# A change to a kernel

A Trainium2 kernel in Tile for eight cores. Each change is traced through the code before it is run; then its result is given, and at the end why.

## The inputs

From the reference program:

~~~python
kernel_name = 'mk_adj_resnorm_d4_adj_r2_62e921'
~~~

The reference program's inputs, by name, type and shape, before any split over the cores:

~~~text
x: bfloat16 [64, 128, 128]
adj: bfloat16 [64, 128, 128]
L0_gnn_Wq: bfloat16 [128, 128]
L0_gnn_Wk: bfloat16 [128, 128]
L0_gnn_Wv: bfloat16 [128, 128]
L1_gnn_W_l: bfloat16 [128, 128]
L1_gnn_W_r: bfloat16 [128, 128]
L1_gnn_w_attn: bfloat16 [16]
L2_gnn_W1: bfloat16 [256, 128]
L2_gnn_b1: bfloat16 [128]
L2_gnn_W2: bfloat16 [128, 128]
L2_gnn_b2: bfloat16 [128]
L2_gnn_gamma: bfloat16 [128]
L2_gnn_beta: bfloat16 [128]
L3_gnn_weight: bfloat16 [128, 128]
L3_gnn_bias: bfloat16 [128]
~~~

## The kernel

This version passes the check below.

~~~python
import numpy as np
import concourse.bass as bass
from concourse import mybir
from concourse.kernels.custom_comms.mesh import tile_mesh_allgather_device
FP32 = mybir.dt.float32
BF16 = mybir.dt.bfloat16
FP16 = mybir.dt.float16
AF = mybir.ActivationFunctionType
ALU = mybir.AluOpType
AX = mybir.AxisListType
G = 8
P = 128
NCH = 10
E = NCH * P
PIECES = [(0, 512), (512, 512), (1024, 256)]
BIG = -1.0e30
EPS = 1e-5
SLOPE = 0.2
def input_shard_spec():
    ax = ("core_a", "core_b", "hbm")
    return {"x": (ax, None, None), "adj": (ax, None, None)}
def kernel(tc, ins, outs):
    nc = tc.nc
    out = outs[0]
    nc.scalar.preload_act_table_set("natural_log_exp_and_others")
    with (
        tc.sbuf_pool(name="const", bufs=1) as cp,
        tc.sbuf_pool(name="keep", bufs=1) as kp,
        tc.psum_pool(name="psz", bufs=3) as psz,
        tc.psum_pool(name="psc", bufs=3) as psc,
        tc.psum_pool(name="psm", bufs=2) as psm,
    ):
      x4 = kp.tile([P, G, P], BF16, name="x4")
      with tc.sbuf_pool(name="work", bufs=2) as wp, tc.sbuf_pool(name="big", bufs=1) as bp, tc.sbuf_pool(name="w3", bufs=3) as w3, tc.sbuf_pool(name="w4", bufs=4) as w4:
        X = kp.tile([P, G, P], BF16, name="X")
        A = kp.tile([P, G, P], BF16, name="A")
        adj = ins["adj"].rearrange("g i j -> i g j")
        xin = ins["x"].rearrange("g n h -> n g h")
        nc.sync.dma_start(out=A[:, 0:4, :], in_=adj[:, 0:4, :])
        nc.scalar.dma_start(out=X[:, 0:4, :], in_=xin[:, 0:4, :])
        nc.sync.dma_start(out=A[:, 4:8, :], in_=adj[:, 4:8, :])
        nc.scalar.dma_start(out=X[:, 4:8, :], in_=xin[:, 4:8, :])
        def load(name, shape, src, eng):
            t = cp.tile(shape, BF16, name=name)
            eng.dma_start(out=t[:], in_=src)
            return t
        Wq = load("Wq", [P, P], ins["L0_gnn_Wq"][:, :], nc.sync)
        Wk = load("Wk", [P, P], ins["L0_gnn_Wk"][:, :], nc.sync)
        Wv = load("Wv", [P, P], ins["L0_gnn_Wv"][:, :], nc.sync)
        Wl = load("Wl", [P, P], ins["L1_gnn_W_l"][:, :], nc.gpsimd)
        Wr = load("Wr", [P, P], ins["L1_gnn_W_r"][:, :], nc.gpsimd)
        W1 = load("W1", [P, 2, P], ins["L2_gnn_W1"].rearrange("(a h) k -> h a k", a=2), nc.gpsimd)
        W2 = load("W2", [P, P], ins["L2_gnn_W2"][:, :], nc.gpsimd)
        W3 = load("W3", [P, P], ins["L3_gnn_weight"][:, :], nc.gpsimd)
        cols = cp.tile([P, 8], BF16, name="cols")
        for k, nm in enumerate(["L2_gnn_b1", "L2_gnn_b2", "L2_gnn_gamma", "L2_gnn_beta", "L3_gnn_bias"]):
            nc.gpsimd.dma_start(out=cols[:, k : k + 1], in_=ins[nm][:].unsqueeze(1))
        wa = ins["L1_gnn_w_attn"]
        for h in range(8):
            nc.sync.dma_start(out=cols[16 * h : 16 * h + 16, 5:6], in_=wa[:].unsqueeze(1))
        ones = cp.tile([P, P], BF16, name="ones")
        nc.vector.memset(ones[:], 1.0)
        ident = cp.tile([P, P], BF16, name="ident")
        nc.gpsimd.affine_select(out=ident[:], in_=ones[:], pattern=[[-1, P]], compare_op=ALU.is_equal, fill=0.0, base=0, channel_multiplier=1)
        U = cp.tile([P, P], BF16, name="U")
        nc.gpsimd.affine_select(out=U[:], in_=ones[:], pattern=[[1, P]], compare_op=ALU.is_gt, fill=0.0, base=0, channel_multiplier=-1)
        C = cp.tile([P, P], BF16, name="C")
        nc.vector.tensor_scalar(out=C[:], in0=ident[:], scalar1=-1.0 / P, scalar2=None, op0=ALU.add)
        iota = cp.tile([P, E + 2], FP16, name="iota")
        nc.gpsimd.iota(iota[:], pattern=[[1, E + 2]], base=0, channel_multiplier=0, allow_small_or_imprecise_dtypes=True)
        icol = cp.tile([P, 1], BF16, name="icol")
        nc.gpsimd.iota(icol[:], pattern=[[1, 1]], base=1, channel_multiplier=1, allow_small_or_imprecise_dtypes=True)
        negbig = cp.tile([P, 32], BF16, name="negbig")
        nc.vector.memset(negbig[:], BIG)
        epsc = cp.tile([P, 1], FP32, name="epsc")
        nc.vector.memset(epsc[:], EPS)
        ones16 = cp.tile([P, 1], BF16, name="ones16")
        nc.vector.memset(ones16[:], 1.0)
        def mm(o, l, r, start=True, stop=True, **kw):
            nc.tensor.matmul(o, lhsT=l, rhs=r, start=start, stop=stop, **kw)
        wps = psz.tile([P, 512], FP32, name="z")
        mm(wps[:, 0:128], Wq[:], Wk[:])
        mm(wps[:, 128:256], Wv[:], C[:])
        mm(wps[:, 256:384], Wl[:], ident[:])
        mm(wps[:, 384:512], Wr[:], ident[:])
        Mqk = cp.tile([P, P], BF16, name="Mqk")
        nc.vector.tensor_copy(out=Mqk[:], in_=wps[:, 0:128])
        WvTC = cp.tile([P, P], BF16, name="WvTC")
        nc.vector.tensor_copy(out=WvTC[:], in_=wps[:, 128:256])
        WlrT = cp.tile([P, 2, P], BF16, name="WlrT")
        nc.vector.tensor_copy(out=WlrT[:].rearrange("p a b -> p (a b)"), in_=wps[:, 256:512])
        def center_rows(name, W):
            m = cp.tile([P, 1], FP32, name=name + "m")
            nc.vector.tensor_reduce(out=m[:], in_=W[:], axis=AX.X, op=ALU.add)
            nc.vector.tensor_scalar(out=m[:], in0=m[:], scalar1=1.0 / P, scalar2=None, op0=ALU.mult)
            t = cp.tile([P, P], BF16, name=name)
            nc.vector.tensor_scalar(out=t[:], in0=W[:], scalar1=m[:], scalar2=None, op0=ALU.subtract)
            return t
        W2c = center_rows("W2c", W2)
        W3c = center_rows("W3c", W3)
        colsf = cp.tile([P, 8], FP32, name="colsf")
        nc.vector.tensor_copy(out=colsf[:, 0:6], in_=cols[:, 0:6])
        gC = cp.tile([P, P], BF16, name="gC")
        nc.vector.tensor_scalar(out=gC[:], in0=C[:], scalar1=colsf[:, 2:3], scalar2=None, op0=ALU.mult)
        rps = psz.tile([P, 512], FP32, name="z")
        mm(rps[:, 384:385], C[:], cols[:, 1:2])
        b2c = cp.tile([P, 1], FP32, name="b2c")
        nc.vector.tensor_copy(out=b2c[:], in_=rps[:, 384:385])
        bg = cp.tile([P, 2], BF16, name="bg")
        nc.vector.tensor_copy(out=bg[:, 0:1], in_=cols[:, 3:4])
        nc.vector.tensor_tensor(out=bg[:, 1:2], in0=b2c[:], in1=colsf[:, 2:3], op=ALU.mult)
        mm(rps[0:2, 0:128], bg[:], C[:])
        mm(rps[0:1, 128:256], cols[:, 4:5], C[:])
        rows2 = cp.tile([2, P], BF16, name="rows2")
        nc.vector.tensor_copy(out=rows2[:], in_=rps[0:2, 0:128])
        biasC = cp.tile([1, P], BF16, name="biasC")
        nc.vector.tensor_copy(out=biasC[:], in_=rps[0:1, 128:256])
        b1row = cp.tile([1, 2, P], BF16, name="b1row")
        nc.vector.memset(b1row[:], 0.0)
        nc.gpsimd.dma_start(out=b1row[:, 0, :], in_=ins["L2_gnn_b1"][:].unsqueeze(0))
        wblk = cp.tile([P, 32], BF16, name="wblk")
        blk = cp.tile([P, 32], BF16, name="blk")
        nc.gpsimd.affine_select(out=blk[:], in_=ones[:, 0:32], pattern=[[-16, 32]], compare_op=ALU.is_ge, fill=0.0, base=0, channel_multiplier=1)
        nc.gpsimd.affine_select(out=blk[:], in_=blk[:], pattern=[[16, 32]], compare_op=ALU.is_ge, fill=0.0, base=15, channel_multiplier=-1)
        nc.vector.tensor_scalar(out=wblk[:], in0=blk[:], scalar1=colsf[:, 5:6], scalar2=None, op0=ALU.mult)
        wblk8 = cp.tile([P, 32], BF16, name="wblk8")
        nc.vector.tensor_scalar(out=wblk8[:], in0=wblk[:], scalar1=1.0 - SLOPE, scalar2=None, op0=ALU.mult)
        slps = psm.tile([P, 512], FP32, name="m")
        mm(slps[:, 0:32], Wl[:], wblk[:])
        Wsl = cp.tile([P, 32], BF16, name="Wsl")
        nc.vector.tensor_scalar(out=Wsl[:], in0=slps[:, 0:32], scalar1=SLOPE, scalar2=None, op0=ALU.mult)
        deg = cp.tile([P, G], FP32, name="deg")
        degb = cp.tile([P, G], BF16, name="degb")
        lo = cp.tile([P, G], FP32, name="lo")
        hi = cp.tile([P, G], FP32, name="hi")
        him1 = cp.tile([P, G], FP32, name="him1")
        half = cp.tile([P, G], FP32, name="half")
        nmid = cp.tile([P, G], FP32, name="nmid")
        dn = cp.tile([P, G], FP32, name="dn")
        one_c = cp.tile([P, 1], FP32, name="one_c")
        nc.vector.memset(one_c[:], 1.0)
        R = kp.tile([P, G, P], FP16, name="R")
        x1 = kp.tile([P, G, P], BF16, name="x1")
        x2 = kp.tile([P, G, P], BF16, name="x2")
        x3 = kp.tile([P, G, P], BF16, name="x3")
        AnT = kp.tile([P, G, P], BF16, name="AnT")
        SI, SJ, SIT = [None] * G, [None] * G, [None] * G
        scale = float(P) ** -0.5
        def ztile():
            return psz.tile([P, 4, P], FP32, name="z")
        def flat(ap):
            return ap.rearrange("p a b -> p (a b)")
        def evac(eng, o, i):
            if eng == "act":
                nc.scalar.copy(out=o, in_=i)
            else:
                nc.vector.tensor_copy(out=o, in_=i)
        def rsqrt_act(t, src, n, bias):
            nc.scalar.activation(out=t, in_=src, func=AF.Ln, bias=bias, scale=1.0 / n)
            nc.scalar.activation(out=t, in_=t, func=AF.Exp, scale=-0.5)
        def layernorm_rows(y, dst):
            sq = wp.tile([P, 4, P], BF16, name="sq")
            nc.scalar.activation(out=sq[:], in_=y, func=AF.Square)
            ss = wp.tile([P, 4], FP32, name="ss")
            nc.vector.tensor_reduce(out=ss[:], in_=sq[:], axis=AX.X, op=ALU.add)
            rsqrt_act(ss[:], ss[:], P, epsc[:])
            nc.vector.tensor_tensor(out=dst, in0=y, in1=ss[:].unsqueeze(2).to_broadcast([P, 4, P]), op=ALU.mult)
        def transpose4(src, name):
            ps = psm.tile([P, 4, P], BF16, name="m")
            for k in range(4):
                nc.tensor.transpose(ps[:, k, :], src[:, k, :], ident[:])
            t = wp.tile([P, 4, P], BF16, name=name)
            evac("act", t[:], ps[:])
            return t
        def degrees(q):
            s = slice(4 * q, 4 * q + 4)
            nc.vector.tensor_reduce(out=deg[:, s], in_=A[:, s, :], axis=AX.X, op=ALU.add)
            nc.vector.tensor_copy(out=degb[:, s], in_=deg[:, s])
            lops = psm.tile([P, 512], FP32, name="m")
            mm(lops[:, 0:4], U[:], degb[:, s])
            nc.vector.tensor_copy(out=lo[:, s], in_=lops[:, 0:4])
            nc.vector.tensor_tensor(out=hi[:, s], in0=lo[:, s], in1=deg[:, s], op=ALU.add)
            nc.vector.tensor_scalar(out=him1[:, s], in0=hi[:, s], scalar1=-1.0, scalar2=None, op0=ALU.add)
            if q == 0:
                nc.vector.tensor_scalar(out=half[:, s], in0=deg[:, s], scalar1=0.5, scalar2=None, op0=ALU.mult)
                nc.vector.scalar_tensor_tensor(out=nmid[:, s], in0=lo[:, s], scalar=-1.0, in1=half[:, s], op0=ALU.mult, op1=ALU.subtract)
                nc.vector.tensor_scalar(out=nmid[:, s], in0=nmid[:, s], scalar1=0.5, scalar2=None, op0=ALU.add)
            nc.scalar.activation(out=dn[:, s], in_=deg[:, s], func=AF.Ln, bias=one_c[:], scale=1.0)
            nc.scalar.activation(out=dn[:, s], in_=dn[:, s], func=AF.Exp, scale=-0.5)
        def structure(g):
            t = wp.tile([P, E], FP16, name="sit_t")
            si = kp.tile([P, E], BF16, name=f"SI{g}")
            if g < 4:
                nc.scalar.activation(out=t[:], in_=iota[:, 0:E], func=AF.Abs, bias=nmid[:, g : g + 1])
                nc.vector.tensor_scalar(out=si[:], in0=t[:], scalar1=half[:, g : g + 1], scalar2=None, op0=ALU.is_lt)
            else:
                nc.vector.tensor_scalar(out=t[:], in0=iota[:, 0:E], scalar1=lo[:, g : g + 1], scalar2=him1[:, g : g + 1], op0=ALU.max, op1=ALU.min)
                nc.vector.tensor_tensor(out=si[:], in0=t[:], in1=iota[:, 0:E], op=ALU.is_equal)
            cum = wp.tile([P, P], FP16, name="cum")
            nc.vector.tensor_tensor_scan(out=cum[:], data0=A[:, g, :], data1=A[:, g, :], initial=lo[:, g : g + 1], op0=ALU.add, op1=ALU.bypass)
            nc.vector.tensor_tensor(out=R[:, g, :], in0=cum[:], in1=A[:, g, :], op=ALU.mult)
            yield
            sj = kp.tile([P, E], BF16, name=f"SJ{g}")
            for (o, w) in PIECES:
                ps = flat(ztile()[:])
                mm(ps[:, 0:w], R[:, g, :], si[:, o : o + w])
                nc.vector.tensor_tensor(out=sj[:, o : o + w], in0=ps[:, 0:w], in1=iota[:, o + 1 : o + w + 1], op=ALU.is_equal)
                yield
            SI[g], SJ[g] = si, sj
            sit = kp.tile([P, NCH, P], BF16, name=f"SIT{g}")
            if g in (0, 1):
                for (c0, n) in [(0, 8), (8, 2)]:
                    ps = psm.tile([P, 8, P], BF16, name="m")
                    for c in range(n):
                        nc.tensor.transpose(ps[:, c, :], si[:, (c0 + c) * P : (c0 + c + 1) * P], ident[:])
                    evac("act", sit[:, c0 : c0 + n, :], ps[:, 0:n, :])
            else:
                ie = psm.tile([P, 512], FP32, name="m")
                for c in range(NCH):
                    mm(ie[:, c : c + 1], si[:, c * P : (c + 1) * P], icol[:])
                ies = kp.tile([P, NCH], FP32, name=f"ies{g}")
                nc.scalar.copy(out=ies[:], in_=ie[:, 0:NCH])
                for c in range(NCH):
                    nc.gpsimd.tensor_scalar(out=sit[:, c, :], in0=iota[:, 1 : P + 1], scalar1=ies[:, c : c + 1], scalar2=None, op0=ALU.is_equal)
            SIT[g] = sit
            yield
        def layer0(q):
            g0 = 4 * q
            mbias = wp.tile([P, 4, P], BF16, name="mbias")
            nc.vector.tensor_scalar(out=mbias[:], in0=A[:, g0 : g0 + 4, :], scalar1=0.0, scalar2=BIG, op0=ALU.is_equal, op1=ALU.mult)
            xT = transpose4(X[:, g0 : g0 + 4, :], "xT")
            yield
            tps = ztile()
            mm(flat(tps[:]), Mqk[:], flat(xT[:]))
            TT = wp.tile([P, 4, P], BF16, name="TT")
            evac("act", TT[:], tps[:])
            yield
            lps = ztile()
            for k in range(4):
                mm(lps[:, k, :], TT[:, k, :], xT[:, k, :])
            em = wp.tile([P, 4, P], FP32, name="em")
            nc.vector.scalar_tensor_tensor(out=em[:], in0=lps[:], scalar=scale, in1=mbias[:], op0=ALU.mult, op1=ALU.add)
            mx = wp.tile([P, 4], FP32, name="mx")
            nc.vector.tensor_reduce(out=mx[:], in_=em[:], axis=AX.X, op=ALU.max, negate=True)
            yield
            pe = wp.tile([P, 4, P], BF16, name="pe")
            sm = wp.tile([P, 4], FP32, name="sm")
            for k in range(4):
                nc.scalar.activation(out=pe[:, k, :], in_=em[:, k, :], func=AF.Exp, bias=mx[:, k : k + 1], accum_out=sm[:, k : k + 1])
            nc.vector.reciprocal(out=sm[:], in_=sm[:])
            yield
            pr = wp.tile([P, 4, P], BF16, name="pr")
            for k in range(4):
                nc.vector.scalar_tensor_tensor(out=pr[:, k, :], in0=pe[:, k, :], scalar=sm[:, k : k + 1], in1=A[:, g0 + k, :], op0=ALU.mult, op1=ALU.add)
            yield
            pT = transpose4(pr, "pT")
            yield
            px = ztile()
            for k in range(4):
                mm(px[:, k, :], X[:, g0 + k, :], pT[:, k, :])
            pxT = wp.tile([P, 4, P], BF16, name="pxT")
            evac("act", pxT[:], px[:])
            yield
            y = ztile()
            for k in range(4):
                mm(y[:, k, :], pxT[:, k, :], WvTC[:], True, False)
                mm(y[:, k, :], xT[:, k, :], C[:], False, True)
            layernorm_rows(y[:], x1[:, g0 : g0 + 4, :])
            yield
        def layer1(q):
            g0 = 4 * q
            xT = transpose4(x1[:, g0 : g0 + 4, :], "x1T")
            yield
            Glr = wp.tile([P, 4, 2, P], BF16, name="Glr")
            for k2 in range(2):
                ps = psz.tile([P, 2, 2, P], FP32, name="z")
                for k in range(2):
                    mm(flat(ps[:, k]), xT[:, 2 * k2 + k, :], flat(WlrT[:]))
                evac("act", Glr[:, 2 * k2 : 2 * k2 + 2], ps[:])
                yield
            sl_ps = psm.tile([P, 4, 32], FP32, name="m")
            for k in range(4):
                mm(sl_ps[:, k, :], xT[:, k, :], Wsl[:])
            sl = wp.tile([P, 4, 32], BF16, name="sl")
            evac("act", sl[:], sl_ps[:])
            reset = bp.tile([P, E + 1], BF16, name="reset")
            hies = []
            for k in range(4):
                hie = w4.tile([P, E + 2], BF16, name="hie")
                nc.vector.tensor_scalar(out=hie[:], in0=iota[:], scalar1=hi[:, g0 + k : g0 + k + 1], scalar2=None, op0=ALU.is_equal)
                hies.append(hie)
            yield
            for (o, w) in [(0, 512), (512, 512), (1024, 257)]:
                ps = psm.tile([P, 512], FP32, name="m")
                for k in range(4):
                    mm(ps[32 * k : 32 * k + 32, 0:w], negbig[:], hies[k][:, o : o + w], tile_position=(0, 32 * k))
                evac("act", reset[:, o : o + w], ps[:, 0:w])
                yield
            mrun = bp.tile([P, E], FP32, name="mrun")
            scs = [psc.tile([P, 512], FP32, name="sc") for _ in range(3)]
            pend = None
            def score(args):
                sc, k, o, w, lz = args
                mm(sc[32 * k : 32 * k + 32, 0:w], sl[:, k, :], SJ[g0 + k][:, o : o + w], True, False, tile_position=(0, 32 * k))
                mm(sc[32 * k : 32 * k + 32, 0:w], wblk8[:], lz[:, 0:w], False, True, tile_position=(0, 32 * k))
                if k == 3:
                    init = -1.0e30 if o == 0 else mrun[:, o - 1 : o]
                    nc.vector.tensor_tensor_scan(out=mrun[:, o : o + w], data0=reset[:, o : o + w], data1=sc[:, 0:w], initial=init, op0=ALU.add, op1=ALU.max)
            for (o, w), sc in zip(PIECES, scs):
                for k in range(4):
                    g = g0 + k
                    z = flat(ztile()[:])
                    mm(z[:, 0:w], Glr[:, k, 1, :], SI[g][:, o : o + w], True, False)
                    mm(z[:, 0:w], Glr[:, k, 0, :], SJ[g][:, o : o + w], False, True)
                    lz = w4.tile([P, 512], BF16, name="lz")
                    nc.scalar.activation(out=lz[:, 0:w], in_=z[:, 0:w], func=AF.Relu)
                    if pend:
                        score(pend)
                    pend = (sc, k, o, w, lz)
                    yield
            score(pend)
            yield
            mseg = mrun
            nc.vector.tensor_tensor_scan(out=mseg[:, ::-1], data0=reset[:, E:0:-1], data1=mrun[:, ::-1], initial=-1.0e30, op0=ALU.add, op1=ALU.max)
            yield
            pexp = wp.tile([P, E], BF16, name="pexp")
            for (o, w), sc in zip(PIECES, scs):
                nc.vector.tensor_tensor(out=mrun[:, o : o + w], in0=sc[:, 0:w], in1=mseg[:, o : o + w], op=ALU.subtract)
                nc.scalar.activation(out=pexp[:, o : o + w], in_=mrun[:, o : o + w], func=AF.Exp)
            yield
            V = bp.tile([P, 4, NCH, 136], BF16, name="V")
            for (c0, n) in [(0, 8), (8, 2)]:
                ps = psm.tile([P, 8, P], BF16, name="m")
                for c in range(n):
                    nc.tensor.transpose(ps[:, c, :], pexp[:, (c0 + c) * P : (c0 + c + 1) * P], ident[:])
                nc.vector.tensor_copy(
                    out=V[:, :, c0 : c0 + n, 128:136],
                    in_=ps[:, 0:n, :].rearrange("p c (g h) -> p g c h", g=4)[:, :, :, 0:8],
                )
                yield
            y1 = wp.tile([P, 4, P], FP32, name="y1")
            mean = wp.tile([P, 4], FP32, name="mean")
            ss = wp.tile([P, 4], FP32, name="ss1")
            def scatter(k):
                g = g0 + k
                u = psm.tile([P, 136], FP32, name="m")
                for c in range(NCH):
                    mm(u[:], SIT[g][:, c, :], V[:, k, c, :], c == 0, c == NCH - 1)
                rd = wp.tile([P, 8], FP32, name="rd")
                nc.vector.reciprocal(out=rd[:], in_=u[:, 128:136])
                r = wp.tile([P, P], BF16, name="r")
                nc.vector.tensor_tensor(out=r[:].rearrange("p (h f) -> p h f", h=8), in0=u[:, 0:128].rearrange("p (h f) -> p h f", h=8), in1=rd[:].unsqueeze(2).to_broadcast([P, 8, 16]), op=ALU.mult)
                r2 = wp.tile([P, P], BF16, name="r2")
                nc.vector.scalar_tensor_tensor(out=r2[:], in0=r[:], scalar=SLOPE, in1=r[:], op0=ALU.mult, op1=ALU.max)
                nc.vector.scalar_tensor_tensor(out=y1[:, k, :], in0=r2[:], scalar=1.0, in1=x1[:, g, :], op0=ALU.mult, op1=ALU.add, accum_out=mean[:, k : k + 1])
            for k in range(4):
                g = g0 + k
                for (c0, n) in [(0, 4), (4, 4), (8, 2)]:
                    ps = ztile()
                    for c in range(n):
                        mm(ps[:, c, :], SJ[g][:, (c0 + c) * P : (c0 + c + 1) * P], Glr[:, k, 1, :])
                    nc.vector.tensor_tensor(
                        out=V[:, k, c0 : c0 + n, 0:128].rearrange("p c (h f) -> p c h f", h=8),
                        in0=ps[:, 0:n, :].rearrange("p c (h f) -> p c h f", h=8),
                        in1=V[:, k, c0 : c0 + n, 128:136].unsqueeze(3).to_broadcast([P, n, 8, 16]),
                        op=ALU.mult,
                    )
                    yield
                if k > 0:
                    scatter(k - 1)
                    yield
            scatter(3)
            yield
            nm = wp.tile([P, 4], FP32, name="nm")
            nc.vector.tensor_scalar(out=nm[:], in0=mean[:], scalar1=-1.0 / P, scalar2=None, op0=ALU.mult)
            sq = wp.tile([P, P], BF16, name="sq1")
            for k in range(4):
                nc.scalar.activation(out=sq[:], in_=y1[:, k, :], func=AF.Square, bias=nm[:, k : k + 1], accum_out=ss[:, k : k + 1])
            rsqrt_act(ss[:], ss[:], P, epsc[:])
            for k in range(4):
                nc.vector.tensor_scalar(out=x2[:, g0 + k, :], in0=y1[:, k, :], scalar1=nm[:, k : k + 1], scalar2=ss[:, k : k + 1], op0=ALU.add, op1=ALU.mult)
            yield
        def layer2(q):
            g0 = 4 * q
            xT = transpose4(x2[:, g0 : g0 + 4, :], "x2T")
            yield
            Hij = wp.tile([P, 4, 2, P], BF16, name="Hij")
            for k2 in range(2):
                ps = psz.tile([P, 2, 2, P], FP32, name="z")
                for k in range(2):
                    mm(flat(ps[:, k]), xT[:, 2 * k2 + k, :], flat(W1[:]), True, False)
                    mm(flat(ps[:, k]), ones[0:1, :], flat(b1row[:]), False, True)
                evac("act", Hij[:, 2 * k2 : 2 * k2 + 2], ps[:])
                yield
            aggT = wp.tile([P, 4, P], BF16, name="aggT")
            dr = wp.tile([P, 4, 2], BF16, name="dr")
            nc.vector.tensor_copy(out=dr[:, :, 0:1], in_=deg[:, g0 : g0 + 4].unsqueeze(2))
            hs, sqs, sitrs, ybs = [None] * 4, [None] * 4, [None] * 4, [None] * 4
            def za(k, p):
                g = g0 + k
                o, w = PIECES[p]
                if p == 0:
                    hs[k] = w4.tile([P, E], BF16, name="h")
                z = flat(ztile()[:])
                mm(z[:, 0:w], Hij[:, k, 0, :], SI[g][:, o : o + w], True, False)
                mm(z[:, 0:w], Hij[:, k, 1, :], SJ[g][:, o : o + w], False, True)
                nc.scalar.activation(out=hs[k][:, o : o + w], in_=z[:, 0:w], func=AF.Relu)
            def yt(k, p):
                o, w = PIECES[p]
                if p == 0:
                    sqs[k] = w3.tile([P, E], BF16, name="sqT")
                yT = flat(ztile()[:])
                mm(yT[:, 0:w], W2c[:], hs[k][:, o : o + w])
                nc.scalar.activation(out=sqs[k][:, o : o + w], in_=yT[:, 0:w], func=AF.Square, bias=b2c[:])
            def rstd(k):
                var = psm.tile([P, 512], FP32, name="m")
                for c in range(NCH):
                    mm(var[:, c : c + 1], sqs[k][:, c * P : (c + 1) * P], ones16[:])
                re = wp.tile([P, NCH], FP32, name="re")
                rsqrt_act(re[:], var[:, 0:NCH], P, epsc[:])
                sitrs[k] = w3.tile([P, NCH, P], BF16, name="sitr")
                nc.gpsimd.tensor_tensor(out=sitrs[k][:], in0=SIT[g0 + k][:], in1=re[:].unsqueeze(2).to_broadcast([P, NCH, P]), op=ALU.mult)
            def yb(k, p):
                c0, n = [(0, 4), (4, 4), (8, 2)][p]
                if p == 0:
                    ybs[k] = w3.tile([P, NCH, P], BF16, name="yb")
                ps = ztile()
                for c in range(n):
                    mm(ps[:, c, :], hs[k][:, (c0 + c) * P : (c0 + c + 1) * P], W2c[:])
                evac("act" if q == 0 else "dve", ybs[k][:, c0 : c0 + n, :], ps[:, 0:n, :])
            def agg(k):
                ag = psm.tile([P, P], FP32, name="m")
                for c in range(NCH):
                    mm(ag[:], ybs[k][:, c, :], sitrs[k][:, c, :], c == 0, c == NCH - 1)
                evac("act", aggT[:, k, :], ag[:])
                rs = psm.tile([P, 1], FP32, name="m")
                for c in range(NCH):
                    mm(rs[:], sitrs[k][:, c, :], ones16[:], c == 0, c == NCH - 1)
                nc.vector.tensor_copy(out=dr[:, k, 1:2], in_=rs[:])
            for step in range(7):
                for p in range(3):
                    if step < 4:
                        za(step, p)
                    if 0 <= step - 1 < 4:
                        yt(step - 1, p)
                        yb(step - 1, p)
                    yield
                if 0 <= step - 1 < 4:
                    rstd(step - 1)
                if 0 <= step - 3 < 4:
                    agg(step - 3)
                yield
            drp = psm.tile([2, 4, P], FP32, name="m")
            for k in range(4):
                mm(drp[:, k, :], dr[:, k, :], ident[:])
            drow = wp.tile([2, 4, P], BF16, name="drow")
            evac("act", drow[:], drp[:])
            y = ztile()
            for k in range(4):
                g = g0 + k
                mm(y[:, k, :], ident[:], x2[:, g, :], True, False)
                mm(y[:, k, :], aggT[:, k, :], gC[:], False, False)
                mm(y[:, k, :], drow[:, k, :], rows2[:], False, True)
            layernorm_rows(y[:], x3[:, g0 : g0 + 4, :])
            yield
        def norm_adj(q):
            g0 = 4 * q
            B = wp.tile([P, 4, P], BF16, name="Bn")
            for k in range(4):
                nc.vector.tensor_tensor(out=B[:, k, :], in0=A[:, g0 + k, :], in1=ident[:], op=ALU.add)
                nc.vector.tensor_scalar(out=B[:, k, :], in0=B[:, k, :], scalar1=dn[:, g0 + k : g0 + k + 1], scalar2=None, op0=ALU.mult)
            yield
            ps = psm.tile([P, 4, P], BF16, name="m")
            for k in range(4):
                nc.tensor.transpose(ps[:, k, :], B[:, k, :], ident[:])
            nc.vector.tensor_tensor(out=AnT[:, g0 : g0 + 4, :], in0=ps[:], in1=dn[:, g0 : g0 + 4].unsqueeze(2).to_broadcast([P, 4, P]), op=ALU.mult)
            yield
        def layer3(q):
            g0 = 4 * q
            px = ztile()
            for k in range(4):
                mm(px[:, k, :], x3[:, g0 + k, :], AnT[:, g0 + k, :])
            pxT = wp.tile([P, 4, P], BF16, name="pxT")
            evac("act", pxT[:], px[:])
            yield
            y = ztile()
            for k in range(4):
                mm(y[:, k, :], ident[:], x3[:, g0 + k, :], True, False)
                mm(y[:, k, :], pxT[:, k, :], W3c[:], False, False)
                mm(y[:, k, :], ones[0:1, :], biasC[:], False, True)
            layernorm_rows(y[:], x4[:, g0 : g0 + 4, :])
            yield
        def chain(*gens):
            for gg in gens:
                yield from gg
        def run(*pairs):
            live = [list(p) for p in pairs]
            while live:
                for p in list(live):
                    for _ in range(p[1]):
                        try:
                            next(p[0])
                        except StopIteration:
                            live.remove(p)
                            break
        degrees(0)
        run((layer0(0), 1), (chain(*[structure(g) for g in range(4)]), 2))
        degrees(1)
        run((layer1(0), 2), (chain(layer0(1), *[structure(g) for g in range(4, 8)]), 1))
        run((chain(norm_adj(0), layer2(0), layer3(0)), 1), (layer1(1), 1))
        run((chain(norm_adj(1), layer2(1), layer3(1)), 1))
      with tc.sbuf_pool(name="ex", bufs=1) as ep:
        every = ep.tile([P, 8, G * P], BF16, name="every")
        tile_mesh_allgather_device(tc, every[:], x4[:].rearrange("p g f -> p (g f)"), "R p f -> S p R f", replica_groups=[list(range(8))])
        nc.sync.dma_start(out=out.rearrange("(r g) n f -> n r g f", r=8)[:, 0:4], in_=every[:, 0:4].rearrange("p r (g f) -> p r g f", g=G))
        nc.scalar.dma_start(out=out.rearrange("(r g) n f -> n r g f", r=8)[:, 4:8], in_=every[:, 4:8].rearrange("p r (g f) -> p r g f", g=G))
~~~

## The check

Each version is built for the chip and then run in the instruction-level simulator with its race detector on. The run must end, and the outputs must be finite and agree with the reference within bounds. A version can fail by a data race, a semaphore race, a deadlock, NaN or inf, wrong values, a read of memory that it has not written, or a refusal by the build. The simulator fills memory that was never written with NaN and refuses most reads of bytes that still belong to an earlier tile. Tile gives a tile its slot at its first write; tiles of one tag take their slots in the order in which the code first writes them, while other ready work may be reordered; a deadlock over slots is found when the kernel is built.

## Change 1, to the kernel above

~~~diff
--- before.py
+++ after.py
@@ -1,7 +1,7 @@
 import numpy as np
 import concourse.bass as bass
 from concourse import mybir
-from concourse.kernels.custom_comms.mesh import tile_mesh_allgather_device
+from concourse.libnrt import PhysicalAddress, get_dma_mask_from_physical, logical_to_physical_core_id
 FP32 = mybir.dt.float32
 BF16 = mybir.dt.bfloat16
 FP16 = mybir.dt.float16
@@ -503,14 +503,34 @@
                         except StopIteration:
                             live.remove(p)
                             break
+        bufs = [nc.dram_tensor(f"gather{q}", [8, 4, P, P], BF16) for q in range(2)]
+        def send(cc, q):
+            total = 0
+            for lg in range(8):
+                ps, pd = [logical_to_physical_core_id(c, 0, trn_type="TRN2") for c in (lg, 0)]
+                total += bin(get_dma_mask_from_physical(ps, pd)).count("1")
+            for arm in tc.SwitchCoreId([mybir.EngineType.Pool], n=256):
+                r = arm.logical % 8
+                dst = logical_to_physical_core_id(arm.logical - r, arm.node_id_4 & 1, trn_type="TRN2")
+                pa = PhysicalAddress.from_phys(dst)
+                cc.remote_dma(
+                    bufs[q][r].rearrange("g n f -> n g f"),
+                    x4[:, 4 * q : 4 * q + 4, :],
+                    remote_sem=cc.sems[q],
+                    pid=pa.pnc,
+                    routing_id=pa.rid,
+                    dma_engine_mask=get_dma_mask_from_physical(arm.pa.phys, dst),
+                )
+                if r == 0:
+                    cc.wait_inc(cc.sems[q], total, acquire=[bufs[q][:]])
+            dst = out.rearrange("(r q g) n f -> q r (g n f)", r=8, q=2)[q]
+            nc.sync.dma_start(out=dst, in_=bufs[q].rearrange("r g n f -> r (g n f)"))
         degrees(0)
         run((layer0(0), 1), (chain(*[structure(g) for g in range(4)]), 2))
         degrees(1)
         run((layer1(0), 2), (chain(layer0(1), *[structure(g) for g in range(4, 8)]), 1))
-        run((chain(norm_adj(0), layer2(0), layer3(0)), 1), (layer1(1), 1))
-        run((chain(norm_adj(1), layer2(1), layer3(1)), 1))
-      with tc.sbuf_pool(name="ex", bufs=1) as ep:
-        every = ep.tile([P, 8, G * P], BF16, name="every")
-        tile_mesh_allgather_device(tc, every[:], x4[:].rearrange("p g f -> p (g f)"), "R p f -> S p R f", replica_groups=[list(range(8))])
-        nc.sync.dma_start(out=out.rearrange("(r g) n f -> n r g f", r=8)[:, 0:4], in_=every[:, 0:4].rearrange("p r (g f) -> p r g f", g=G))
-        nc.scalar.dma_start(out=out.rearrange("(r g) n f -> n r g f", r=8)[:, 4:8], in_=every[:, 4:8].rearrange("p r (g f) -> p r g f", g=G))
+        with tc.collective(replica_groups=[list(range(8))], shared_outs=[b[:] for b in bufs], sems=2) as cc:
+            run((chain(norm_adj(0), layer2(0), layer3(0)), 1), (layer1(1), 1))
+            send(cc, 0)
+            run((chain(norm_adj(1), layer2(1), layer3(1)), 1))
+            send(cc, 1)
~~~

### Trace

1. The diff, hunk by hunk.
 - Import: `tile_mesh_allgather_device` goes; `PhysicalAddress`, `get_dma_mask_from_physical` and `logical_to_physical_core_id` arrive.
 - `bufs`: two DRAM tensors `gather0` and `gather1`, each `[8, 4, 128, 128]` BF16.
 - `send(cc, q)`: a Python count `total`, a Pool switch over 256 core ids, one `cc.remote_dma` per arm, a `wait_inc` in arms with `r == 0`, then a sync DMA from `bufs[q]` to `out`.
 - Schedule: `send(cc, 0)` sits between the last two `run` calls, `send(cc, 1)` after them, all inside `tc.collective(... sems=2)`.
 - Removed: pool `ex`, tile `every`, the allgather and two output DMAs.

2. Names. `bufs`, `send`, `pd` and `pa` are new. Inside `send`, `ps` and `dst` are locals; `dst` is a physical core id in the loop and is rebound to an output view only after the loop ends. `tile_mesh_allgather_device` has no remaining use. Nothing here is undefined.

3. Output indexing. `out` has 64 graphs: 8 ranks times `G = 8`. The view `"(r q g) n f -> q r (g n f)"` with r=8, q=2 gives g=4, so graph = 8r + 4q + g. For r=0, q=0 it covers graphs 0 to 3; r=3, q=1 covers 28 to 31; r=7, q=1 covers 60 to 63. The old store used `"(r g) n f"` with g=8, graph = 8r + g. Source slice `x4[:, 4*q : 4*q+4, :]` holds local graphs 4q to 4q+3. The orders agree.

4. Element layout of the transfer. The destination `bufs[q][r].rearrange("g n f -> n g f")` is `[128, 4, 128]`; the source slice has shape `[128, 4, 128]`, partition n. Both are BF16, so no cast. Each run is 128 elements, 256 bytes, 512 runs in all, far under the descriptor limit of the SP and ACT queues, which this Pool transfer does not use in any case. The SBUF side takes its partitions from dim 0 alone. The output copy reads `[8, 65536]` contiguous BF16 rows, 128 KiB each; 65536 has many divisors, so the rows can be cut without falling to single elements.

5. Does each send read finished data? `x4[:, 0:4]` is written by `layernorm_rows` in `layer3(0)`, which lies in the first `run`, before `send(cc, 0)` in program order. `x4[:, 4:8]` is written by `layer3(1)` before `send(cc, 1)`. Tile records the read-after-write from the access history, so Pool waits for the VectorE multiply. While the first transfer is still reading columns 0 to 3, `layer3(1)` writes columns 4 to 7, which are disjoint bytes. `x4` belongs to `kp` with `bufs=1` and its own name, so no later tile takes its slot.

6. Counts on the semaphores. `total` loops lg = 0..7, forms the physical pair (lg, 0), and adds the number of bits in that pair's engine mask. Each arm passes `get_dma_mask_from_physical(arm.pa.phys, dst)`, with `dst` the physical id of logical `arm.logical - r`. For logical 0, 3 and 7, r is 0, 3 and 7 and `arm.logical - r` is 0 each time, so the same eight pairs are used. The Trainium skill's DMA page says each participating engine's last descriptor posts a strongly ordered +1 after that engine's data. A sum of mask bits matches one post per engine over eight senders, the self-send included. How `remote_dma` posts with a mask is not printed. The sum being the full one, no partial set of engines can satisfy the wait if that is the rule.

7. Could the two halves satisfy each other's wait? Half 0 uses `cc.sems[0]` and half 1 uses `cc.sems[1]`, with `sems=2`. A fast core's second send cannot count towards the first wait. Each semaphore is waited on once, at its complete total. No two streams share a counter.

8. Could the wait hang? On core 0, Pool issues its own `remote_dma` before `wait_inc` in the same arm. The other cores have no wait in `send`, so they do not depend on core 0's progress past its entry to the collective. Core 0's Pool stalls in `send(cc, 0)`, and its `layer2(1)` gpsimd multiplies come later. Peers reach their first send without needing that work, since it needs only their own layers. For half 1, peers need their own Pool only. No cycle appears.

9. Slots. All generators of the first `run` end before `send(cc, 0)` is traced, so no tile's use straddles the switch except `kp` and `cp` tiles. The tag order of `wp`, `w3`, `w4` and PSUM tiles is unchanged. `every` was 8·1024·2 = 16 KiB per partition in `ex`, and no SBUF tile is added.

10. Does the output copy follow arrival? On core 0, `wait_inc(..., acquire=[bufs[q][:]])` names exactly the bytes that the sync DMA reads, so Tile sees an acquisition on Pool followed by a read on SP. Remote writes to eight disjoint `bufs[q][r]` blocks precede the semaphore posts. The output halves are disjoint, so the two stores need no mutual order.

11. What of cores 1 to 7? They run the same `nc.sync.dma_start(out=dst, in_=bufs[q]...)`, yet no one writes their own `bufs`: every destination is core `arm.logical - r`, the group's first. Their copies carry unwritten DRAM into their own `out`. The former allgather filled `every` on all eight. Whether the comparison takes each core's `out` or the first core's only is not printed; the deliberate guard `if r == 0` fits a result read at the group's first core. This stays open as the main risk, of NaN in an output or a refused read.

12. Premature remote writes. `bufs` is listed in `shared_outs`, and the collective opens before `norm_adj(0)`, well ahead of the first send. Its readiness handshake is inside the library and not shown. Apart from its self-send into `bufs[q][0]`, core 0 reads or writes nothing in `bufs` before its acquire, so an early arrival would overwrite no live data.

13. Weighing. Layout, ordering, counts and progress close on core 0. The riskiest new access is the sync read of `bufs[q]`: on the root, the `wait_inc` with its `acquire` closes it; on the others it reads unfilled memory, which counts only if those outputs are examined or such a DMA read is refused. A pass is the likelier forecast, with NaN on non-root cores next.

Verdict before the run: it passes the check (chance of passing: 64 in 100).

### Result

The version produced NaN or inf.

~~~text
concourse.bass_interp.WorkerFailure: Worker process crashed during simulation: 3 (exit code 1), 6 (exit code 1)
Worker 3 raised bass_rust.NonfiniteError: gather0 has 524288 nan elements, 100%
(The other workers' errors are in this exception's `raised`, and on stderr.)
~~~

## Trying a fix

Step 11 found this: workers 3 and 6 are not the root, so their `gather0`, 524288 elements and 100% NaN, receives no send, yet the copy after the join reads it. The repair must confine the copy to the `r == 0` arms, behind their announced count.

~~~diff
--- before.py
+++ after.py
@@ -524,6 +524,6 @@
                 if r == 0:
                     cc.wait_inc(cc.sems[q], total, acquire=[bufs[q][:]])
-            dst = out.rearrange("(r q g) n f -> q r (g n f)", r=8, q=2)[q]
-            nc.sync.dma_start(out=dst, in_=bufs[q].rearrange("r g n f -> r (g n f)"))
+                    res = out.rearrange("(r q g) n f -> q r (g n f)", r=8, q=2)[q]
+                    nc.gpsimd.dma_start(out=res, in_=bufs[q].rearrange("r g n f -> r (g n f)"))
         degrees(0)
         run((layer0(0), 1), (chain(*[structure(g) for g in range(4)]), 2))
~~~

Only the root now reads `bufs[q]`, and a dependent inside an arm waits for that arm's count, so the read follows all eight arrivals. The copy moves to Pool, the engine of the switch; peers need nothing from the root's Pool past its entry to the collective, so no cycle arises. The chief risk is that the check also examines `out` on cores 1 to 7, which stays unwritten there. A lesser risk is a refusal of the copy inside the arm. Chance of passing: 62 in 100.

The patched version passed the check.

The run confirms that the root-only copy passes and that the outputs of the other cores were not needed; the patched version was not run on a chip. The patch cures the fault: the unfilled read is gone. It gives up the store on the sync queue: on the root, Pool now waits for the arrivals before the later `nc.gpsimd.tensor_tensor` calls of `layer2(1)`. Sending to all eight cores would be another mend.

## Why change 1 failed

A dependent traced after the join waits for the largest count that any arm announced, and the join pads the others up to it. This rule of the tools lets a core that receives nothing go on to read; a count supplies no data. The check fills unwritten memory with NaN. Before the change, the allgather filled `every` on every core.

The patched version never stores on cores 1 to 7 and still passes, so their outputs are not needed. On a chip those cores would only copy leftover DRAM into unused outputs, and only the checker objects.

The trace in hindsight. Step 11 found the fault, saying "Their copies carry unwritten DRAM into their own `out`", but left it open on whether the other cores' outputs are compared, and step 13 forecast a pass. That question did not decide the case: the check fails a DMA's BF16 read of memory that the version has not written. The unguarded store and the single destination `arm.logical - r` were both printed, so the failing read was certain on seven cores.

Step 8 is false where it says that core 0's Pool "stalls in `send(cc, 0)`". Without `block_collective=True`, `wait_inc` on a slot from `cc.sems` executes nothing and itself holds no engine; later accesses to the buffers in `acquire=` wait. In the failing version the sync store was that access. In the patched version the copy is issued from Pool, so Pool does wait there, and the passing run shows no deadlock.

Step 8's words "The other cores have no wait in `send`" are false too: in the failing version the store after the join waits there for the largest total, but the join pads the count, so that wait ends without core 0. The no-hang finding stands.

Step 10 is loose where it says that Tile sees "an acquisition on Pool": `wait_inc` executes nothing there, and the sync store itself waits for the count. Its finding on the order stands, but for the receiving core only.

To carry over. When an all-to-all exchange becomes a gather to one core, check for each core separately who writes the buffer that every instruction after the core switch reads. A read outside the receiving core's arm runs on the cores that received nothing.
